# A change to a kernel

A Trainium2 kernel in Tile for eight cores. Each change is traced through the code before it is run; then its result is given, and at the end why.

## The inputs

From the reference program:

~~~python
kernel_name = 'mk_vit_tower_d1_tok_img1024_r4_5c4c7e'
~~~

The reference program's inputs, by name, type and shape, before any split over the cores:

~~~text
x: bfloat16 [64, 3, 224, 224]
L0_tok_W: bfloat16 [768, 256]
L0_attn_Wq_down: bfloat16 [256, 1024]
L0_attn_Wk_down: bfloat16 [256, 1024]
L0_attn_Wv_down: bfloat16 [256, 1024]
L0_attn_Wq_up_c: bfloat16 [64, 8]
L0_attn_Wq_up_e: bfloat16 [64, 8]
L0_attn_Wk_up_c: bfloat16 [64, 8]
L0_attn_Wk_up_e: bfloat16 [64, 8]
L0_attn_Wv_up: bfloat16 [64, 16]
L0_attn_Wc: bfloat16 [256, 256]
L0_ffn_w1: bfloat16 [1024, 256]
L0_ffn_b1: bfloat16 [1024]
L0_ffn_w2: bfloat16 [256, 1024]
L0_ffn_b2: bfloat16 [256]
~~~

## The kernel

This version passes the check below.

~~~python
from contextlib import ExitStack
import numpy as np
import ml_dtypes
import concourse.bass as bass
from concourse import mybir
from concourse.replica_groups import get_cc_xor_peer_info
BF = mybir.dt.bfloat16
FH = mybir.dt.float16
F32 = mybir.dt.float32
ACTF = mybir.ActivationFunctionType
ALU = mybir.AluOpType
AX = mybir.AxisListType
T = 196
NI = 8
PAIR = 2 * T
NG = NI // 2
LAG = 7
NTOK = NI * T
TT = 112
EPS = 1e-5
SHIFT = 36.0
M_MAX = 3.0e4
L_HI = float(np.exp(80.0))
L_LO = float(np.exp(-74.0))
def input_shard_spec():
    return {"x": (("core_a", "core_b", "hbm"), None, None, None)}
def _constants():
    bf = ml_dtypes.bfloat16
    ident = np.eye(128, dtype=np.float32)
    q = np.arange(128)[:, None]
    k = np.arange(128)[None, :]
    mask = np.where(k > q, -1e30, 0.0).astype(np.float32)
    mask4 = np.tile(mask, (1, 4))
    sel = np.zeros((128, 4, 128), np.float32)
    for g in range(4):
        for t in range(4):
            sel[32 * g + t, t, :] = -1.0
    gm = np.zeros((128, 128), np.float32)
    for g in range(4):
        b = 32 * g
        for d in range(8):
            gm[b + d, b + d] = 1.0
            for src in (8, 16):
                for dst in (8, 16):
                    gm[b + src + d, b + dst + d] = 1.0
    ones = np.full((128, 128), 1.0 / 256, np.float32)
    cen = np.zeros((128, 2, 256), np.float32)
    for c in range(2):
        for p in range(128):
            cen[p, c, :] = -1.0 / 256
            cen[p, c, c * 128 + p] += 1.0
    gneg = np.zeros((128, 128), np.float32)
    for g in range(4):
        gneg[32 * g : 32 * g + 32, 32 * g + 24] = -0.5
    bfc = np.concatenate([ident, mask4, ones, cen.reshape(128, -1), gneg], axis=1).astype(bf)
    fhc = np.concatenate([sel.reshape(128, -1), gm, ident], axis=1).astype(np.float16)
    inv = 1.0 / 10000.0 ** (np.arange(0, 8, 2, dtype=np.float32) / 8)
    fr = np.arange(T, dtype=np.float32)[:, None] * inv[None, :]
    emb = np.concatenate([fr, fr], axis=-1).T
    slot = np.concatenate([np.ones((8, T)), np.cos(emb), np.sin(emb), np.zeros((8, T))], axis=0)
    row24 = (np.arange(128) % 32 == 24).astype(np.float32)[:, None]
    tab = np.concatenate([np.tile(np.tile(slot, (4, 1)), (1, 2)), row24], axis=1).astype(np.float32)
    return bfc, fhc, tab
def kernel(tc, ins, outs):
    nc = tc.nc
    out = outs[0]
    x = ins["x"]
    bfc_np, fhc_np, tab_np = _constants()
    fhc_d = nc.inline_tensor(fhc_np, name="fhc")
    bfc_d = nc.inline_tensor(bfc_np, name="bfc")
    tab_d = nc.inline_tensor(tab_np, name="ropetab")
    with (
        tc.tile_pool(name="const", bufs=1) as cp,
        tc.tile_pool(name="wk", bufs=2) as wk,
        tc.tile_pool(name="dram", bufs=1, space=bass.MemoryType.DRAM) as dp,
        tc.tile_pool(name="mm", bufs=4, space=bass.MemoryType.PSUM) as mm,
        tc.tile_pool(name="sps", bufs=2, space=bass.MemoryType.PSUM) as sps,
    ):
        su_cm = tc.tile_pool(name="setup", bufs=1)
        su = su_cm.__enter__()
        nc.scalar.preload_act_table_set("natural_log_exp_and_others")
        xs = []
        def load_x(g, engs):
            t = su.tile([96, 14, 224], BF, name="xs", bufs=2)
            for k in range(6):
                engs[k % len(engs)].dma_start(
                    out=t[16 * k : 16 * k + 16],
                    in_=x[2 * g + k // 3, k % 3].rearrange("(py i) w -> i py w", i=16),
                )
            xs.append(t)
        hsc = [dp.tile([96, 3136], BF, name=f"scr{g}") for g in range(NG)]
        xtok = []
        wd = {}
        def permute_x(g):
            xp = su.tile([96, 3136], BF, name="xp", bufs=2)
            xpv = xp[:].rearrange("p (j py px) -> p j py px", j=16, py=14)
            xsv = xs[g][:].rearrange("p py (px j) -> p j py px", j=16)
            if g == 0:
                nc.vector.tensor_copy(xpv[:, :, 0:9], xsv[:, :, 0:9])
                nc.scalar.copy(xpv[:, :, 9:14], xsv[:, :, 9:14])
            else:
                for j in range(0, 16, 8):
                    nc.vector.tensor_copy(xpv[:, j : j + 8], xsv[:, j : j + 8])
            nc.sync.dma_start(out=hsc[g][:], in_=xp[:])
            if g == 0:
                load_wd("v", nc.sync)
            t = su.tile([98, 4, 768], BF, name="xtok", bufs=2)
            nc.sync.dma_start(
                out=t[:], in_=hsc[g][:].rearrange("p f -> (p f)").rearrange("(a p f) -> p a f", a=4, f=768)
            )
            xtok.append(t)
        ET = mybir.EngineType
        order = ExitStack()
        order.enter_context(tc.manual_schedule(engines={ET.PE, ET.Activation, ET.DVE, ET.Pool, ET.SP}))
        load_x(0, (nc.sync, nc.scalar))
        bfc = cp.tile([128, bfc_np.shape[1]], BF, name="bfc")
        nc.scalar.dma_start(out=bfc[:], in_=bfc_d[:])
        ident = bfc[:, 0:128]
        mask4 = bfc[:, 128:640]
        ones = bfc[:, 640:768]
        cen = bfc[:, 768:1280].rearrange("p (c f) -> p c f", c=2)
        gneg = bfc[:, 1280:1408]
        us = su.tile([128, 48], BF, name="us")
        uo = 0
        uoff = {}
        for n in ("q_up_c", "q_up_e", "k_up_c", "k_up_e", "v_up"):
            w = ins[f"L0_attn_W{n}"]
            d = w.shape[1]
            uoff[n] = uo
            nc.gpsimd.dma_start(out=us[:, uo : uo + d], in_=w[:, :].unsqueeze(0).to_broadcast([2, 64, d]))
            uo += d
        def load_wd(n, eng):
            wd[n] = su.tile([128, 2, 1024], BF, name=f"wd{n}")
            eng.dma_start(out=wd[n][:], in_=ins[f"L0_attn_W{n}_down"].rearrange("(k p) h -> p k h", p=128))
        load_wd("q", nc.scalar)
        permute_x(0)
        load_wd("k", nc.scalar)
        wtok = cp.tile([128, 6, 256], BF, name="wtok")
        nc.scalar.dma_start(out=wtok[:], in_=ins["L0_tok_W"].rearrange("(k p) h -> p k h", p=128))
        fhc = cp.tile([128, fhc_np.shape[1]], FH, name="fhc")
        nc.scalar.dma_start(out=fhc[:], in_=fhc_d[:])
        sel = fhc[:, 0:512].rearrange("p (t k) -> p t k", t=4)
        gmat = fhc[:, 512:640]
        identh = fhc[:, 640:768]
        tabt = cp.tile([128, PAIR + 1], F32, name="tab")
        nc.scalar.dma_start(out=tabt[:], in_=tab_d[:])
        tab = tabt[:, 0:PAIR]
        kone = tabt[:, PAIR : PAIR + 1]
        load_x(1, (nc.sync,))
        wc = cp.tile([128, 2, 256], BF, name="wc")
        w1n = su.tile([128, 8, 256], BF, name="w1n")
        w2n = su.tile([128, 2, 1024], BF, name="w2n")
        b1b = cp.tile([128, 8], BF, name="b1b")
        b1 = cp.tile([128, 8], F32, name="b1")
        b2 = cp.tile([128, 256], BF, name="b2")
        def late_loads():
            load_x(2, (nc.sync,))
            permute_x(1)
            load_x(3, (nc.sync,))
            nc.sync.dma_start(out=wc[:], in_=ins["L0_attn_Wc"].rearrange("(k p) h -> p k h", p=128))
            nc.sync.dma_start(out=w1n[:], in_=ins["L0_ffn_w1"].rearrange("(k p) d -> p k d", p=128))
            nc.sync.dma_start(out=w2n[:], in_=ins["L0_ffn_w2"].rearrange("(k p) h -> p k h", p=128))
            with nc.allow_non_contiguous_dma(reason="small bias"):
                nc.sync.dma_start(out=b1b[:], in_=ins["L0_ffn_b1"].rearrange("(k p) -> p k", p=128))
            nc.sync.dma_start(out=b2[:], in_=ins["L0_ffn_b2"].rearrange("(o d) -> o d", o=1).to_broadcast([128, 256]))
        u = {}
        for n in "qk":
            ut = cp.tile([128, 64], BF, name=f"u{n}")
            nc.gpsimd.memset(ut[:], 0.0)
            c0, e0 = uoff[f"{n}_up_c"], uoff[f"{n}_up_e"]
            for hh in range(2):
                rows = slice(64 * hh, 64 * hh + 64)
                o = 32 * hh
                nc.gpsimd.tensor_copy(ut[rows, o : o + 8], us[rows, c0 : c0 + 8])
                nc.gpsimd.tensor_copy(ut[rows, o + 8 : o + 16], us[rows, e0 : e0 + 8])
                e = us[rows, e0 : e0 + 8].rearrange("p (i two) -> p i two", two=2)
                r = ut[rows, o + 16 : o + 24].rearrange("p (i two) -> p i two", two=2)
                nc.gpsimd.tensor_scalar(r[:, :, 0], e[:, :, 1], -1.0, None, ALU.mult)
                nc.gpsimd.tensor_copy(r[:, :, 1], e[:, :, 0])
            u[n] = ut
        ut = cp.tile([128, 32], BF, name="uv")
        nc.gpsimd.memset(ut[:], 0.0)
        for hh in range(2):
            rows = slice(64 * hh, 64 * hh + 64)
            nc.gpsimd.tensor_copy(ut[rows, 16 * hh : 16 * hh + 16], us[rows, uoff["v_up"] : uoff["v_up"] + 16])
        u["v"] = ut
        eps = cp.tile([128, 1], F32, name="eps")
        nc.gpsimd.memset(eps[:], EPS)
        nshift = cp.tile([128, 1], F32, name="nshift")
        nc.gpsimd.memset(nshift[:], -SHIFT)
        onec = cp.tile([128, 1], F32, name="onec")
        nc.gpsimd.memset(onec[:], 1.0)
        vaug = [cp.tile([128, 2, 16, 17], BF, name=f"vaug{i}") for i in range(NI)]
        for i in range(NI):
            nc.gpsimd.memset(vaug[i][:, :, :, 16], 1.0)
        rcall = cp.tile([128, NG, 2, 2, 16], F32, name="rcall")
        nc.gpsimd.memset(rcall[:], 1.0)
        qas = [cp.tile([128, 4, PAIR], FH, name=f"qa{g}") for g in range(NG)]
        kas = [cp.tile([128, 4, PAIR], FH, name=f"ka{g}") for g in range(NG)]
        hts = [cp.tile([128, 2, PAIR], BF, name=f"ht{g}") for g in range(NG)]
        h1t = cp.tile([128, 2, NTOK], BF, name="h1t")
        z2t = cp.tile([128, 2, NTOK], BF, name="z2t")
        wf = {}
        for n, width in (("q", 64), ("k", 64), ("v", 32)):
            wdt = su.tile([128, 8, 256], BF, name="wdt", bufs=2)
            for i in range(2):
                ps = mm.tile([128, 8, 128], BF, name="mmt", tag="mm")
                for j in range(8):
                    nc.tensor.transpose(ps[:, j, :], wd[n][:, i, j * 128 : (j + 1) * 128], ident)
                (nc.scalar.copy if i else nc.vector.tensor_copy)(wdt[:, :, i * 128 : (i + 1) * 128], ps[:])
            wf[n] = cp.tile([128, 2, 8 * width], FH, name=f"wf{n}")
            for i in range(2):
                ps = mm.tile([128, 512], F32, name="mmt", tag="mm")
                for j in range(8):
                    nc.tensor.matmul(
                        ps[:, j * width : (j + 1) * width],
                        wdt[:, j, i * 128 : (i + 1) * 128],
                        u[n][:],
                        start=True,
                        stop=True,
                    )
                nc.scalar.activation(
                    wf[n][:, i, :], ps[:, 0 : 8 * width], ACTF.Copy, scale=0.25 if n == "q" else 1.0
                )
        w1t = cp.tile([128, 2, 1024], BF, name="w1t")
        w2t = cp.tile([128, 8, 256], BF, name="w2t")
        alpha1 = cp.tile([128, 8], F32, name="alpha1")
        alpha2 = cp.tile([128, 2], F32, name="alpha2")
        def binarize():
            nc.gpsimd.tensor_copy(b1[:], b1b[:])
            nc.vector.tensor_reduce(alpha1[:], w1n[:], AX.X, ALU.add, apply_absolute_value=True)
            nc.vector.tensor_scalar(alpha1[:], alpha1[:], 1.0 / 256, None, ALU.mult)
            yield
            nc.vector.tensor_reduce(alpha2[:], w2n[:], AX.X, ALU.add, apply_absolute_value=True)
            nc.vector.tensor_scalar(alpha2[:], alpha2[:], 1.0 / 1024, None, ALU.mult)
            yield
            s1 = su.tile([128, 8, 256], BF, name="s1")
            s2 = su.tile([128, 2, 1024], BF, name="s2")
            for i in range(2):
                nc.scalar.activation(s1[:, 4 * i : 4 * i + 4], w1n[:, 4 * i : 4 * i + 4], ACTF.Sign)
                yield
                nc.scalar.activation(s2[:, i], w2n[:, i], ACTF.Sign)
                yield
            yield
            for i in range(2):
                nc.vector.tensor_scalar(s2[:, i, :], s2[:, i, :], alpha2[:, i : i + 1], None, ALU.mult)
            for i in range(2):
                yield
                ps = mm.tile([128, 8, 128], BF, name="mmt", tag="mm")
                for j in range(8):
                    nc.tensor.transpose(ps[:, j, :], s1[:, j, i * 128 : (i + 1) * 128], ident)
                nc.vector.tensor_copy(w1t[:, i, :], ps[:].rearrange("p j f -> p (j f)"))
                ps = mm.tile([128, 8, 128], BF, name="mmt", tag="mm")
                for j in range(8):
                    nc.tensor.transpose(ps[:, j, :], s2[:, i, j * 128 : (j + 1) * 128], ident)
                nc.vector.tensor_copy(w2t[:, :, i * 128 : (i + 1) * 128], ps[:])
        def layernorm(src, n, zdst, stage=False):
            hc = []
            sq = wk.tile([128, 2, PAIR], BF, name="sq", bufs=2)
            for m in range(2):
                ps = mm.tile([128, 512], F32, name="mmt", tag="mm")
                for c in range(2):
                    nc.tensor.matmul(
                        ps[:, 0:n], cen[:, c, m * 128 : (m + 1) * 128], src(c), start=(c == 0), stop=(c == 1)
                    )
                if stage:
                    c = wk.tile([128, PAIR], BF, name="hc", bufs=4)
                    nc.vector.tensor_copy(c[:, 0:n], ps[:, 0:n])
                    nc.vector.tensor_tensor(sq[:, m, 0:n], c[:, 0:n], c[:, 0:n], op=ALU.mult)
                    ps = c
                else:
                    nc.scalar.activation(sq[:, m, 0:n], ps[:, 0:n], ACTF.Square)
                hc.append(ps)
            yield
            var = mm.tile([128, 512], F32, name="mmt", tag="mm")
            for m in range(2):
                nc.tensor.matmul(var[:, 0:n], ones, sq[:, m, 0:n], start=(m == 0), stop=(m == 1))
            rstd = wk.tile([128, PAIR], F32, name="rstd", bufs=2)
            nc.scalar.activation(rstd[:, 0:n], var[:, 0:n], ACTF.Ln, bias=eps[:])
            nc.scalar.activation(rstd[:, 0:n], rstd[:, 0:n], ACTF.Exp, scale=-0.5)
            for m in range(2):
                nc.vector.tensor_tensor(zdst[:, m, 0:n], hc[m][:, 0:n], rstd[:, 0:n], op=ALU.mult)
        def front(g):
            qa, ka, ht = qas[g], kas[g], hts[g]
            xt = wk.tile([128, 6, PAIR], BF, name="xt", bufs=1)
            for fp in range(3):
                yield
                ps = mm.tile([128, 2, PAIR], BF, name="mmt", tag="mm")
                for f2 in range(2):
                    f = 2 * fp + f2
                    for a in range(4):
                        nc.tensor.transpose(
                            ps[:, f2, a * 98 : (a + 1) * 98],
                            xtok[g][:, a, f * 128 : (f + 1) * 128],
                            ident[0:98, 0:98],
                        )
                (nc.vector.tensor_copy if fp == 1 else nc.scalar.copy)(xt[:, 2 * fp : 2 * fp + 2, :], ps[:])
            for m in range(2):
                yield
                ps = mm.tile([128, 512], F32, name="mmt", tag="mm")
                for f in range(6):
                    nc.tensor.matmul(
                        ps[:, 0:PAIR], wtok[:, f, m * 128 : (m + 1) * 128], xt[:, f, :], start=(f == 0), stop=(f == 5)
                    )
                nc.scalar.copy(ht[:, m, :], ps[:, 0:PAIR])
            zt = wk.tile([128, 2, PAIR], FH, name="zt", bufs=2)
            yield
            yield from layernorm(lambda c: ht[:, c, :], PAIR, zt)
            kt = wk.tile([128, 4, PAIR], FH, name="kt", bufs=2)
            def kq(t):
                ps = sps.tile([128, 2, 512], F32, name="s", tag="s")
                for i, n in enumerate("kq"):
                    for c in range(2):
                        nc.tensor.matmul(
                            ps[:, i, 0:PAIR], wf[n][:, c, t * 128 : (t + 1) * 128], zt[:, c, :], start=(c == 0), stop=(c == 1)
                        )
                for i, dst in enumerate((kt, qa)):
                    nc.vector.tensor_tensor(dst[:, t, :], ps[:, i, 0:PAIR], tab, op=ALU.mult)
            prs = {}
            def gsum(t):
                ps = mm.tile([128, 512], F32, name="mmt", tag="mm")
                nc.tensor.matmul(ps[:, 0:PAIR], gmat, kt[:, t, :], start=True, stop=True)
                nc.scalar.activation(ka[:, t, :], ps[:, 0:PAIR], ACTF.Identity, bias=kone)
                tmp = wk.tile([128, PAIR], BF, name="tmp", bufs=2)
                prs[t] = wk.tile([128, PAIR], BF, name="pr", bufs=4)
                if t % 2:
                    nc.gpsimd.tensor_tensor(tmp[:], qa[:, t, :], ka[:, t, :], op=ALU.add)
                    nc.gpsimd.tensor_tensor(prs[t][:], tmp[:], qa[:, t, :], op=ALU.mult)
                else:
                    nc.vector.tensor_tensor(tmp[:], qa[:, t, :], ka[:, t, :], op=ALU.add)
                    nc.vector.tensor_tensor(prs[t][:], tmp[:], qa[:, t, :], op=ALU.mult)
            def mrow(t):
                ps = mm.tile([128, 512], F32, name="mmt", tag="mm")
                nc.tensor.matmul(ps[:, 0:PAIR], gneg, prs[t][:], start=True, stop=True)
                nc.vector.scalar_tensor_tensor(
                    qa[:, t, :], ps[:, 0:PAIR], -M_MAX, qa[:, t, :], op0=ALU.max, op1=ALU.add
                )
            def vproj(im):
                va = vaug[2 * g + im]
                o = im * T
                ps = mm.tile([128, 2, 256], F32, name="mmt", tag="mm")
                for kk, (k0, kn) in enumerate(((0, 128), (128, 68))):
                    for c in range(2):
                        nc.tensor.matmul(
                            ps[0:kn, kk, :], zt[:, c, o + k0 : o + k0 + kn], wf["v"][:, c, :], start=(c == 0), stop=(c == 1)
                        )
                    nc.scalar.copy(va[0:kn, kk, :, 0:16], ps[0:kn, kk, :].rearrange("p (h d) -> p h d", h=16))
            yield
            kq(0)
            yield
            kq(1)
            gsum(0)
            yield
            kq(2)
            gsum(1)
            yield
            kq(3)
            mrow(0)
            yield
            gsum(2)
            vproj(0)
            yield
            gsum(3)
            mrow(1)
            yield
            vproj(1)
            mrow(2)
            yield
            mrow(3)
            yield
        def row_max(g, im):
            qa, ka, o = qas[g], kas[g], im * T
            mr = wk.tile([128, 2, 4, 32], FH, name="mr", bufs=1)
            nc.gpsimd.memset(mr[:], 0.0)
            for gp in range(2):
                s = sps.tile([128, 2, 512], F32, name="s", tag="s")
                for a in range(2):
                    nc.tensor.matmul(s[:, a, :], ident, mask4, start=True, stop=False, skip_group_check=True)
                for t in range(4):
                    for a in range(2):
                        r = slice(32 * (2 * gp + a), 32 * (2 * gp + a) + 32)
                        nc.tensor.matmul(
                            s[:, a, t * 128 : (t + 1) * 128], qa[r, t, o : o + 128], ka[r, t, o : o + 128],
                            start=False, stop=True, skip_group_check=True,
                        )
                nc.vector.reduce_max(
                    mr[:, 0, 2 * gp : 2 * gp + 2, 0:4], s[:].rearrange("p a (t k) -> p a t k", t=4), axis=AX.X
                )
                for tp in range(2):
                    s = sps.tile([128, 2, 512], F32, name="s", tag="s")
                    for t2 in range(2):
                        t = 2 * tp + t2
                        for a in range(2):
                            r = slice(32 * (2 * gp + a), 32 * (2 * gp + a) + 32)
                            nc.tensor.matmul(
                                s[0:68, a, t2 * T : (t2 + 1) * T], qa[r, t, o + 128 : o + T], ka[r, t, o : o + T],
                                start=(t2 == 0), stop=False, skip_group_check=True,
                            )
                    for a in range(2):
                        nc.tensor.matmul(
                            s[0:68, a, 0 : 2 * T].rearrange("p (t k) -> p t k", t=2)[:, :, 128:T],
                            ident[0:68, 0:68],
                            mask4[0:68].rearrange("p (t k) -> p t k", t=4)[:, 0:2, 0:68],
                            start=False, stop=True, skip_group_check=True,
                        )
                    nc.vector.reduce_max(
                        mr[0:68, 1, 2 * gp : 2 * gp + 2, 2 * tp : 2 * tp + 2],
                        s[0:68, :, 0 : 2 * T].rearrange("p a (t k) -> p a t k", t=2),
                        axis=AX.X,
                    )
            mt = wk.tile([128, T], FH, name="mt", bufs=1)
            ps = mm.tile([128, 1024], FH, name="mmt", tag="mm")
            nc.tensor.transpose(ps[:, 0:128], mr[:, 0].rearrange("p g t -> p (g t)"), identh)
            nc.tensor.transpose(ps[:, 128:T], mr[0:68, 1].rearrange("p g t -> p (g t)"), identh[0:68, 0:68])
            nc.vector.tensor_copy(mt[:], ps[:, 0:T])
            return mt
        def attend(g, im, yt, exact):
            qa, ka, va, o = qas[g], kas[g], vaug[2 * g + im], im * T
            if exact:
                mt = row_max(g, im)
            bias = {} if exact else {"bias": nshift[:]}
            p0 = wk.tile([128, 2, 2, 2, 2, T], BF, name="p0", bufs=2)
            p1 = wk.tile([128, 2, 2, 4, 68], BF, name="p1", bufs=2)
            def scores(kn, k0, gp, ts, width, pv, n):
                s = sps.tile([128, 2, 512], F32, name="s", tag="s")
                for i, t in enumerate(ts):
                    rs = [slice(32 * (2 * gp + a), 32 * (2 * gp + a) + 32) for a in range(2)]
                    for a in range(2):
                        nc.tensor.matmul(
                            s[0:kn, a, i * width : (i + 1) * width], ka[rs[a], t, o + k0 : o + k0 + kn],
                            qa[rs[a], t, o + k0 : o + T], start=(i == 0), stop=not exact, skip_group_check=True,
                        )
                    for a in range(2 if exact else 0):
                        nc.tensor.matmul(
                            s[0:kn, a, i * width : (i + 1) * width], sel[rs[a], t, 0:kn], mt[rs[a], k0:T],
                            start=False, stop=True, skip_group_check=True,
                        )
                kw = dict(bias)
                if kw:
                    kw["bias"] = nshift[0:kn]
                nc.scalar.activation(
                    pv, s[0:kn, :, 0 : len(ts) * width].rearrange("p a (t k) -> p a t k", t=len(ts)), ACTF.Exp, **kw
                )
                pm = pv.rearrange("p a t k -> p (a t) k")[:, :, 0:kn]
                nc.gpsimd.affine_select(
                    pm, pm, pattern=[[0, 2 * len(ts)], [1, kn]], compare_op=ALU.is_ge, fill=0.0, base=0,
                    channel_multiplier=-1,
                )
            for gp in range(2):
                for tp in range(2):
                    scores(128, 0, gp, (2 * tp, 2 * tp + 1), T, p0[:, gp, tp], 4)
                    yield
                scores(68, 128, gp, (0, 1, 2, 3), 68, p1[0:68, gp], 8)
                yield
            yb = wk.tile([128, 2, 256], BF, name="yb", bufs=2)
            for qt, (q0, qn) in enumerate(((0, 128), (128, 68))):
                if qt:
                    yield
                ps = mm.tile([128, 512], F32, name="mmt", tag="mm")
                yv = ps[:, 0:272].rearrange("p (h d) -> p h d", d=17)
                for h in range(16):
                    if h and h % (8 >> qt) == 0:
                        yield
                    t, gr = h // 4, h % 4
                    pk0 = p0[:, gr // 2, t // 2, gr % 2, t % 2, q0 : q0 + qn]
                    nc.tensor.matmul(yv[0:qn, h, :], pk0, va[:, 0, h, :], start=True, stop=(qt == 0), skip_group_check=True)
                    if qt == 1:
                        nc.tensor.matmul(
                            yv[0:qn, h, :], p1[0:68, gr // 2, gr % 2, t, :], va[0:68, 1, h, :], start=False, stop=True, skip_group_check=True
                        )
                rc = rcall[0:qn, g, im, qt, :]
                nc.vector.reciprocal(rc, yv[0:qn, :, 16])
                nc.vector.tensor_tensor(
                    yb[0:qn, qt, :].rearrange("p (h d) -> p h d", h=16),
                    yv[0:qn, :, 0:16],
                    rc.unsqueeze(2).to_broadcast([qn, 16, 16]),
                    op=ALU.mult,
                )
            yield
            ps = mm.tile([128, 2, 512], BF, name="mmt", tag="mm")
            for c in range(2):
                nc.tensor.transpose(ps[:, c, 0:128], yb[:, 0, c * 128 : (c + 1) * 128], ident)
                nc.tensor.transpose(ps[:, c, 128:T], yb[0:68, 1, c * 128 : (c + 1) * 128], ident[0:68, 0:68])
            nc.scalar.copy(yt[:, :, o : o + T], ps[:, :, 0:T])
        def post(g, yt):
            gs = slice(g * PAIR, (g + 1) * PAIR)
            for m in range(2):
                if m:
                    yield
                ps = mm.tile([128, 512], F32, name="mmt", tag="mm")
                for c in range(2):
                    nc.tensor.matmul(
                        ps[:, 0:PAIR], wc[:, c, m * 128 : (m + 1) * 128], yt[:, c, :], start=(c == 0), stop=(c == 1)
                    )
                nc.vector.tensor_tensor(h1t[:, m, gs], ps[:, 0:PAIR], hts[g][:, m, :], op=ALU.add)
            yield
            yield from layernorm(lambda c: h1t[:, c, gs], PAIR, z2t[:, :, gs], True)
            yield
        def run(gen, n=None):
            for _ in range(1000 if n is None else n):
                if next(gen, run) is run:
                    return False
            return True
        def chain(*gens):
            for gen in gens:
                yield from gen
        def nothing():
            yield
        def steps(gen, n):
            for _ in range(n):
                run(gen, 1)
                yield
        bz = binarize()
        def xload(g):
            permute_x(g)
            yield
        ps = mm.tile([128, 512], F32, name="mmt", tag="mm")
        for _ in range(14):
            nc.tensor.matmul(ps[:], ident, mask4, start=True, stop=True)
        fronts = [front(g) for g in range(NG)]
        yts = [wk.tile([128, 2, PAIR], BF, name="yt", bufs=4) for g in range(NG)]
        first = attend(0, 0, yts[0], False)
        for slot in range(LAG * (NG - 1) + 20):
            if slot == 4:
                late_loads()
            for g in range(2, NG):
                if slot == LAG * (g - 2) + 9:
                    run(xload(g))
            for g in range(NG):
                if slot >= LAG * g:
                    run(fronts[g], 1)
            if slot >= LAG * (NG - 1) + 10 and slot % 2:
                run(first, 1)
        for g in range(NG):
            run(fronts[g])
        side = nothing()
        tail = None
        for i in range(NI):
            g, im = divmod(i, 2)
            att = attend(g, im, yts[g], False) if i else first
            extra = []
            if im == 0 and g > 0:
                extra.append(post(g - 1, yts[g - 1]))
            extra.append(steps(bz, 2))
            if i:
                run(att, 1)
                run(side, 1)
            for k in range(5 if i else 1):
                run(att, 1)
                if tail is not None:
                    run(tail, 1)
                run(side, 1)
            if tail is not None:
                run(tail)
            run(side)
            side = chain(*extra)
            tail = att
        run(side)
        run(bz)
        run(tail)
        run(post(NG - 1, yts[NG - 1]))
        order.close()
        okt = wk.tile([128, NG * 64], F32, name="okt", bufs=1)
        okl = wk.tile([128, NG * 64], F32, name="okl", bufs=1)
        rcf = rcall[:].rearrange("p g i q h -> p (g i q h)")
        nc.vector.tensor_scalar(okt[:], rcf, 1.0 / L_HI, None, ALU.is_ge)
        nc.vector.tensor_scalar(okl[:], rcf, 1.0 / L_LO, None, ALU.is_le)
        nc.vector.tensor_tensor(okt[:], okt[:], okl[:], op=ALU.mult)
        okm = wk.tile([128, 1], F32, name="okm", bufs=1)
        nc.vector.tensor_reduce(okm[:], okt[:], AX.X, ALU.min)
        okp = mm.tile([128, 512], F32, name="mmt", tag="mm")
        nc.tensor.matmul(okp[0:1, 0:1], onec[:], okm[:], start=True, stop=True)
        oki = wk.tile([1, 1], mybir.dt.int32, name="oki", bufs=1)
        nc.vector.tensor_copy(oki[:], okp[0:1, 0:1])
        good = nc.values_load(oki[0:1, 0:1], min_val=0, max_val=128)
        with tc.If(good < 128):
            for g in range(NG):
                yt = wk.tile([128, 2, PAIR], BF, name="yt", bufs=4)
                for im in range(2):
                    run(attend(g, im, yt, True))
                run(post(g, yt))
        su_cm.__exit__(None, None, None)
        fp_cm = tc.tile_pool(name="ffn", bufs=1)
        fp = fp_cm.__enter__()
        NA = NTOK // TT
        pieces = [(0, 4), (4, 8), (8, 12), (12, 14)]
        every = [fp.tile([TT, 8, b - a, 256], BF, name=f"every{i}") for i, (a, b) in enumerate(pieces)]
        mine = [fp.tile([TT, b - a, 256], BF, name=f"mine{i}") for i, (a, b) in enumerate(pieces)]
        ov = out.rearrange("b t d -> (b t) d").rearrange("(r s) d -> r s d", r=8)
        with tc.collective(
            replica_groups=[list(range(8))], shared_outs=[e[:] for e in every], sems=len(pieces)
        ) as cc:
            for pi, (a0, a1) in enumerate(pieces):
                f0, n = a0 * TT, (a1 - a0) * TT
                gt = fp.tile([128, 8, 448], BF, name="gt", bufs=1)
                for j in range(8):
                    ps = mm.tile([128, 512], F32, name="mmt", tag="mm")
                    for c in range(2):
                        nc.tensor.matmul(
                            ps[:, 0:n], w1t[:, c, j * 128 : (j + 1) * 128], z2t[:, c, f0 : f0 + n], start=(c == 0), stop=(c == 1)
                        )
                    nc.scalar.activation(
                        gt[:, j, 0:n], ps[:, 0:n], ACTF.Gelu, bias=b1[:, j : j + 1], scale=alpha1[:, j : j + 1]
                    )
                na = a1 - a0
                gv = gt[:, :, 0:n].rearrange("p j (s a) -> p j s a", a=na)
                hv = h1t[:, :, f0 : f0 + n].rearrange("p c (s a) -> p c s a", a=na)
                for a in range(na):
                    ps = mm.tile([128, 512], F32, name="mmt", tag="mm")
                    for c in range(2):
                        nc.tensor.matmul(
                            ps[0:TT, c * 128 : (c + 1) * 128],
                            hv[:, c, :, a],
                            ident,
                            start=(c == 0),
                            stop=False,
                            skip_group_check=True,
                        )
                    for j in range(8):
                        nc.tensor.matmul(
                            ps[0:TT, 0:256], gv[:, j, :, a], w2t[:, j, :], start=False, stop=(j == 7), skip_group_check=True
                        )
                    nc.vector.tensor_tensor(mine[pi][:, a, :], ps[0:TT, 0:256], b2[0:TT, :], op=ALU.add)
                for arm in tc.SwitchCoreId([mybir.EngineType.Pool], n=128):
                    r = arm.logical % 8
                    if r:
                        nc.gpsimd.memset(every[pi][:, 1:8].rearrange("p r a d -> p (r a d)"), 0.0)
                        to = get_cc_xor_peer_info(arm.logical, r)
                        cc.remote_dma(
                            every[pi][:, r], mine[pi][:], remote_sem=cc.sems[pi],
                            pid=to.peer_pid, routing_id=to.peer_routing_id, dma_engine_mask=to.peer_dma_mask,
                        )
                    else:
                        if pi == 0:
                            cc.wait_entry_barrier(synchronizes=[e[:] for e in every])
                        total = sum(get_cc_xor_peer_info(arm.logical + k, k).peer_dma_mask.bit_count() for k in range(1, 8))
                        cc.wait_inc(cc.sems[pi], total, acquire=[every[pi][:]])
                nc.sync.dma_start(
                    out=ov[0, f0 : f0 + n].rearrange("(p a) d -> p (a d)", p=TT),
                    in_=mine[pi][:].rearrange("p a d -> p (a d)"),
                )
                for lo, hi in ((1, 4), (4, 8)):
                    nc.sync.dma_start(
                        out=ov[lo:hi, f0 : f0 + n].rearrange("r (p a) d -> p r (a d)", p=TT),
                        in_=every[pi][:, lo:hi].rearrange("p r a d -> p r (a d)"),
                    )
        fp_cm.__exit__(None, None, None)
~~~

## The check

Each version is built for the chip and then run in the instruction-level simulator with its race detector on. The run must end, and the outputs must be finite and agree with the reference within bounds. A version can fail by a data race, a semaphore race, a deadlock, NaN or inf, wrong values, a read of memory that it has not written, or a refusal by the build. The simulator fills memory that was never written with NaN and refuses most reads of bytes that still belong to an earlier tile. Tile gives a tile its slot at its first write; tiles of one tag take their slots in the order in which the code first writes them, while other ready work may be reordered; a deadlock over slots is found when the kernel is built. The race detector takes semaphore waits and drains, with what follows from them, as order. Queue order serves between TensorE's matmuls and transposes, except in the row-tile case below; on another engine it does not order a compute instruction's write after an earlier compute instruction's read, whatever the distance. It also counts as data races, when nothing orders them, two engines on one PSUM bank and 32-partition quadrant, reads included; two matmuls from different row tiles of one tiling mode into one bank and quadrant; and two Pool instructions in which different Q7 cores both read or both write the same 16 partitions, the cores being counted from each operand's start partition. A wait on an engine's compute instruction covers its earlier compute instructions. Most reads of SBUF or PSUM bytes last written under another tensor's name are refused, padding included.

## Change 1, to the kernel above

~~~diff
--- before.py
+++ after.py
@@ -529,32 +529,32 @@
             for g in range(NG):
                 if slot >= LAG * g:
                     run(fronts[g], 1)
+            if slot >= LAG * 2 and slot % 3 == 0:
+                run(bz, 1)
             if slot >= LAG * (NG - 1) + 10 and slot % 2:
                 run(first, 1)
         for g in range(NG):
             run(fronts[g])
         side = nothing()
-        tail = None
+        done = tail = None
         for i in range(NI):
             g, im = divmod(i, 2)
             att = attend(g, im, yts[g], False) if i else first
-            extra = []
-            if im == 0 and g > 0:
-                extra.append(post(g - 1, yts[g - 1]))
-            extra.append(steps(bz, 2))
-            if i:
+            for k in range(6 if i else 2):
                 run(att, 1)
-                run(side, 1)
-            for k in range(5 if i else 1):
-                run(att, 1)
+                if k == 1:
+                    if done is not None:
+                        run(done)
+                    if im == 1 and g > 0:
+                        side = chain(side, post(g - 1, yts[g - 1]))
+                    side = chain(side, steps(bz, 1))
                 if tail is not None:
                     run(tail, 1)
-                run(side, 1)
-            if tail is not None:
-                run(tail)
-            run(side)
-            side = chain(*extra)
-            tail = att
+                if k > 1:
+                    run(side, 2 if k > 3 else 1)
+            done, tail = tail, att
+        run(tail, 1)
+        run(done)
         run(side)
         run(bz)
         run(tail)
~~~

### Trace

1. The hunk, in order.
 (a) The slot loop gains `if slot >= LAG * 2 and slot % 3 == 0: run(bz, 1)`. It moves binarize work (`b1`, `alpha1`, `alpha2`, `s1`, `s2`, `w1t`, `w2t`, tag "mm") among the fronts.
 (b) `done = tail = None` adds a third stage to the attention pipeline.
 (c) `for k in range(6 if i else 2)` replaces the former 1+5 (or 1) steps.
 (d) At k == 1, `run(done)` finishes attend i-2, after which `post(g - 1, ...)` is appended when im is 1, then `steps(bz, 1)`.
 (e) `tail` gets one step per k, and `side` gets 1, 1, 2, 2 at k = 2..5.
 (f) The end adds `run(tail, 1)` and `run(done)`. No shape, pool size or semaphore line changes.

2. Steps of `attend`. Each gp gives two `scores` yields and one for the 68-row block, so steps 1 to 6 emit all six scores. Step 7 takes `yb` and the qt=0 `ps`, heads 0..7. Step 8 does heads 8..15, the reciprocal and `yb[:, 0]`, then meets the `if qt: yield`. Steps 9 to 12 each do four heads of qt=1, and step 12 also normalises into `yb[0:68, 1]`. Step 13 transposes `yb` and copies into `yt`.

3. Attend 0. `first` runs at odd slots from 31 in range(41): 31, 33, 35, 37, 39, five steps. Iteration 0 adds k = 0, 1, so steps 6 and 7. Does step 7 read anything unwritten? It reads `p0` from steps 1, 2, 4 and 5, and `vaug[0]`, which front 0 wrote, and `for g in range(NG): run(fronts[g])` comes before the loop. Iteration 1 gives tail six steps, 8 to 13, so attend 0 ends there and `run(done)` at iteration 2 meets an exhausted generator, where `next(gen, run) is run` simply returns. This closes.

4. Attend 1 and the later ones. Iteration 1 gives attend 1 steps 1..6, iteration 2 steps 7..12 as `tail`, and iteration 3 at k = 1 step 13 as `done`. Is `yts[0]` complete when `post(0, yts[0])` is queued? At iteration 3, g = 1 and im = 1, `run(done)` stands before `side = chain(side, post(g - 1, yts[g - 1]))`, and `done` is attend 1 = 2g-1. Middle trip i = 5: done = attend 3, post(1). Last trip i = 7: done = attend 5, post(2). Each post's two `yt` halves are written earlier in the code, and Tile tracks that read after write.

5. The ending. After i = 7, done = attend 6 (12 steps) and tail = attend 7 (6 steps). `run(tail, 1)` does step 7 of attend 7, `run(done)` writes the first half of `yts[3]`, `run(side)` and `run(bz)` drain, `run(tail)` writes the second half, and `post(NG - 1, ...)` follows. No half is missing. `chain` receives its generators as arguments, so rebinding `side` cannot make it refer to itself. An exhausted inner generator makes `yield from` return at once.

6. Slots of `p0`/`p1`, bufs=2. Attend i+2 first writes them in iteration i+2, k = 0. The last read by attend i is step 12, in iteration i+1, k = 5 (step 12 of attend 0 is at k = 4 of iteration 1). The reads come first on the PE in code order, so the new writer waits on instructions already issued. There is no cycle under `manual_schedule`.

7. Slots of `yb`, bufs=2. Could three be live? In iteration i+2 at k = 1, `run(done)` reads the `yb` of attend i, then `run(tail, 1)` makes step 8 of attend i+1 write its own. Attend i's is released before the next is even first written. At the end attend 6 is finished before step 8 of attend 7. This closes with a slot to spare.

8. PSUM tag "mm", four slots. In the attention loop the tail holds one `ps` across yields (step 7 to 8, or 9 to 12). `run(done)` takes one for step 13. A post step takes one at a time: `layernorm(..., True)` copies each `ps` to the SBUF tile `hc`, so only `var` is open later. A bz step opens two in succession, each with its own DVE copy. The worst case is three. During `run(side)` and `run(bz)` at the end, attend 7 holds one, leaving three. Every release is an ACT or DVE instruction placed before the PE instruction that would need the slot. No deadlock is found.

9. "mm" in the slot loop. Front g runs step n at slot 7g + n - 1; the unstaged layernorm holds two slots between steps 7 and 8, that is slots 7g+6 to 7g+7, for instance 20–21 and 27–28. bz runs at 15, 18, 21, 24, 27, 30, 33, 36, 39: nine steps. They are alpha1, alpha2, four Sign steps (21 to 30), an empty one at 33, the scaling of `s2` at 36, and the i = 0 transposes at 39. Only slot 39 uses "mm"; front 3 ended at slot 37, and `first` is still in its scores, which use "sps". The tenth step comes through `steps(bz, 1)` or the final `run(bz)`, before the FFN reads `w1t` and `w2t`.

10. Does early bz read before its loads? `late_loads()` at slot 4 issues `w1n`, `w2n` and `b1b`, and bz starts at 15. Could a blocked DVE or Pool hold up those loads? On SP the instructions that `late_loads()` puts ahead of them are `load_x(2)`, the store and `xtok` load of `permute_x(1)`, `load_x(3)` and `wc`. `load_x(3)` reuses the `xs` slot freed by the DVE copies of `permute_x(1)`, at slot 4. `xtok[2]` (slot 9) and `xtok[3]` (slot 16) come after them on SP, and wait for front 0 at slots 1–3 and front 1 at 8–10. Nothing ahead of `w1n` or `b1b` needs anything from slot 15 on, so the waits run one way only.

11. New neighbours. Pool: `nc.gpsimd.tensor_copy(b1[:], b1b[:])` now stands among the `prs` products of odd t; all these operands start at partition 0, so the same Q7 core serves the same 16 partitions. DVE: alpha and `s2` operands start at partition 0 too, so the mixed-quadrant hang described by the Trainium skill does not arise. `alpha2` as a pointer scalar is read after its writer; the skill's VectorE page warns that the DRAIN does not make that safe, but Tile issues the semaphore, and here 18 slots lie between as well. ACT: Sign beside Ln/Exp may switch table sets; the skill says the back end loads the set before an activation that needs one.

12. PSUM row tiles and accumulation. The 32-row score matmuls write only "sps" tiles; the two row tiles a = 0, 1 go to separate 2 KiB banks. The interleaved tail, post and bz matmuls write "mm" banks, and two live tiles never share a bank. In `yv` a start clears the bits of the whole bank, but each head's two matmuls sit between yields with no other group of that bank amid them, so no partial sum loses its bit.

13. Weighing. No fault was met. The riskiest access is post's read of `yts[g - 1]` now that attend's final copy is delayed by an iteration; `run(done)` just above the `chain` line closes it, and at the end `run(done)` and `run(tail)` before `post(NG - 1, ...)`. Slot counts stay within bufs, and the values computed are the same. The forecast is a pass.

Verdict before the run: it passes the check (chance of passing: 94 in 100).

### Result

The version passed the check.

## Why change 1 passed

A near version read memory that it had not written, or went out of bounds:

~~~text
concourse.bass_interp.WorkerFailure: Worker process crashed during simulation: 1 (exit code 1), 2 (exit code 1), 3 (exit code 1), 4 (exit code 1), 5 (exit code 1), 6 (exit code 1), 7 (exit code 1), 8 (exit code 1)
Worker 1 raised RuntimeError: Attempt to read data for sbuf tensor yt_371 (id: 63) accessed memory that's partially uninitialized
(The other workers' errors are in this exception's `raised`, and on stderr.)
~~~

From that version to this one:

~~~diff
--- before.py
+++ after.py
@@ -546,5 +546,5 @@
                     if done is not None:
                         run(done)
-                    if im == 0 and g > 0:
+                    if im == 1 and g > 0:
                         side = chain(side, post(g - 1, yts[g - 1]))
                     side = chain(side, steps(bz, 1))
~~~

The easiest thing to break is `post(g - 1, yts[g - 1])`, because this change moves the last step of attends 1 to 5 an iteration later, and that of attend 6 past the loop. An `attend` has 13 steps, and only the 13th copies into `yt[:, :, o : o + T]`. For each of attends 1 to 5, six steps fall in its own iteration, six in the next as `tail`, and the 13th in the one after, through `run(done)` at `k == 1`.

For `yts[0]`, attend 0 ends in iteration 1, but attend 1 ends only at i = 3. There g = 1 and im = 1, so `if im == 1 and g > 0:` queues post(0) just after `run(done)`. In the same way i = 5 and i = 7 queue post(1) and post(2) after attends 3 and 5. At the end `run(done)` and `run(tail)` finish attends 6 and 7 before the last `post`.

The near version tested `im == 0`. At i = 2 it queued post(0) when `done` was attend 0. The older side work was exhausted, so at k = 2 post's first matmul read all of `yt[:, c, :]` with only columns 0 to 195 written. That fits "partially uninitialized" on `yt_371`; which group that tile is, the message does not say, likely the first. The rule, that a read of unwritten bytes such as this matmul's is refused, comes from the check and the message.

The trace in hindsight. The forecast was right. Step 4 decided it, with step 2's recount of the 13 steps under it: it asked whether both halves of `yts[0]` are written before post(0) is queued, and closed that on `run(done)` standing before the `chain` line at i = 3, 5 and 7. Step 5 did the same for the last group. Step 13 named this as the riskiest access, which is where the near version failed. One detail of step 3 is false, without effect: step 7 of `attend` takes heads 0 to 7, where `t // 2` is 0, so it reads only the parts of `p0` from steps 1 and 4, and those from steps 2 and 5 are first read in step 8. In step 6, k = 0 holds for `p0` only; `p1` is first written at k = 2, which is later and so just as safe. The pass settles for the checker the doubts on slots of `p0`, `yb` and "mm" in steps 6 to 9, and on the earlier binarize work in steps 10 and 11. It settles nothing about the chip.

To carry over. When generators that emit instructions are spread over more iterations, recount in which iteration each producer's last step is emitted, and check that the consumer is queued after the producer of every part it reads, here both images of a `yt`.
